# A change to a kernel

A Trainium2 kernel in raw Bass. Each change is traced through the code before it is run; then its result is given, and at the end why.

## The inputs

From the reference program:

~~~python
kernel_name = 'mk_adj_ffn_d1_adj_r2_0653f6'
~~~

The reference program's inputs, by name, type and shape:

~~~text
x: float32 [8, 1024, 128]
adj: float32 [8, 1024, 1024]
L0_gnn_w_se: float32 [3, 128]
L0_gnn_b_se: float32 [3]
L0_gnn_conv1_w: float32 [128, 128, 1]
L0_gnn_bn1_g: float32 [128]
L0_gnn_bn1_b: float32 [128]
L0_gnn_bn1_m: float32 [128]
L0_gnn_bn1_v: float32 [128]
L0_gnn_conv2_w: float32 [128, 128, 17]
L0_gnn_bn2_g: float32 [128]
L0_gnn_bn2_b: float32 [128]
L0_gnn_bn2_m: float32 [128]
L0_gnn_bn2_v: float32 [128]
L0_gnn_w_msg: float32 [128, 128]
L0_gnn_b_msg: float32 [128]
L0_gnn_w_ih: float32 [384, 256]
L0_gnn_b_ih: float32 [384]
L0_gnn_w_hh: float32 [384, 128]
L0_gnn_b_hh: float32 [384]
L0_ffn_attention_mask: float32 [8, 1, 1, 2048]
L0_ffn_wr: float32 [128, 1]
L0_ffn_br: float32 [1]
L0_ffn_w1: float32 [128, 512]
L0_ffn_b1: float32 [512]
L0_ffn_w2: float32 [512, 128]
L0_ffn_b2: float32 [128]
~~~

## The kernel

This version passes the check below. Parts that the changes do not touch are left out, as marked.

~~~python
from contextlib import ExitStack
import numpy as np
import concourse.bass as bass
from concourse import mybir
F32 = mybir.dt.float32
F32R = mybir.dt.float32r
BF16 = mybir.dt.bfloat16
U32, I32 = mybir.dt.uint32, mybir.dt.int32
ALU = mybir.AluOpType
ACT = mybir.ActivationFunctionType
P = 128
B = 8
N = 1024
T = N // P
D = 128
HALF = 512
NH = N // HALF
TH = HALF // P
K2 = 17
PAD = K2 // 2
HID = 4 * D
HT = HID // D
NU = T * NH
S = 3
EPS = 1e-5
KEEP = N // 2 - 1
NE, NA = 2, 4
NX = 4
ROW = 2 * D + 2
R_W, R_AT = 2 * D, 2 * D + 1
NXS = 7
LAG = 3
W_AT = 11
EARLY = {11: 0, 13: 1, 15: 2}
C_ID, C_TRI, C_MASK = 0, P, 2 * P
U_HI, U_LO, U_ONE, V_HI, V_LO, V_ONE = range(6)
N_CONST = 2 * P + 6
# ... lines 38 to 56 left out
V_WR = V_MSG + D
N_LOADED = V_WR + D
V_SC1, V_SC2, V_SH1, V_SH2, V_T1, V_T2, V_GB, V_NHB, V_EXP = (
    N_LOADED + k for k in (0, 1, 2, 3, 4, 5, 6, 8, 9))
N_VEC = V_EXP + T
W_C1, W_SE, W_MSG, W_IH = 0, D, 2 * D, 3 * D
W_HH, W_F1 = W_IH + 6 * D, W_IH + 9 * D
W_F2 = W_F1 + HID
N_W = W_F2 + HID
def rows_of_embedding(a):
    r = np.zeros((P,) + a.shape[1:], a.dtype)
    for q in range(4):
        for j in range(2):
            r[32 * q + S * j:32 * q + S * (j + 1)] = a
    return r
def lay_out(i):
# ... lines 73 to 78 left out
    vec = np.concatenate([np.stack(vecs, 1), np.tile(g["gnn_b_msg"], (P, 1)),
                          np.tile(g["ffn_wr"].T, (P, 1))], 1)
    ih = g["gnn_w_ih"].reshape(3, D, 2, D).transpose(3, 0, 2, 1).reshape(D, 6 * D)
    hh = g["gnn_w_hh"].reshape(3, D, D).transpose(2, 0, 1).reshape(D, 3 * D)
    f2 = g["ffn_w2"].reshape(HT, P, D).transpose(1, 0, 2).reshape(P, HT * D)
    wall = np.concatenate([g["gnn_conv1_w"][:, :, 0].T, rows_of_embedding(g["gnn_w_se"]).T,
                           g["gnn_w_msg"].T, ih, hh, g["ffn_w1"], f2], 1)
    conv2 = g["gnn_conv2_w"].transpose(1, 2, 0).reshape(D, K2 * D)
    return vec, wall, conv2
def build(nc, x, adj, vectors, weights, conv2_w, const, out):
    ctx = ExitStack()
    with ctx:
        def sb(name, shape, dt=F32):
            return ctx.enter_context(nc.sbuf_tensor(name, shape, dt))
        def bank(name):
            return ctx.enter_context(nc.psum_tensor(name, [P, HALF], F32))
        def sem(name):
            return ctx.enter_context(nc.semaphore(name))
        def f32(ap):
            return ap.bitcast(F32)
# ... lines 99 to 104 left out
        def col(k, n=1):
            return vec[:, k:k + n]
        bmsg = col(V_MSG, D)
        wr = col(V_WR, D)
        wall = sb("wall", [P, 2, N_W], F32R)
        wc2 = sb("wc2", [P, 2, K2 * D], F32R)
        def weight(at):
            return lambda k: wall[:, k, at:at + D]
        xall = sb("xall", [P, NX, T, D])
# ... lines 114 to 121 left out
        xT = sb("xT", [P, 2, N])
        xTH = sb("xTH", [P, 2, N], F32R)
        xTL = sb("xTL", [P, 2, N], F32R)
        wk = sb("wk", [P, N])
        hH = sb("hH", [P, N + 2 * PAD], F32R)
        hL = sb("hL", [P, N + 2 * PAD], F32R)
        sH = sb("sH", [P, N], F32R)
        sL = sb("sL", [P, N], F32R)
        U = sb("U", [P, N], F32R)
        V = sb("V", [P, N], F32R)
        xcH = sb("xcH", [P, N], F32R)
        xcL = sb("xcL", [P, N], F32R)
        nmH, nmL = sH, sL
        msgF = sb("msgF", [P, T, D])
        tr = sb("tr", [P, NH, HALF])
        tz = sb("tz", [P, NH, HALF])
        ga = sb("ga", [P, NH, HALF])
        gn = sb("gn", [P, NH, HALF])
        E = tr
        A = [tz[:, 0, :], tz[:, 1, :], ga[:, 0, :], ga[:, 1, :]]
        flat = adjb[:, :, :].rearrange("p t n -> p (t n)")
        raw_w, raw_c2 = flat[:, 0:N_W], flat[:, N_W:N_W + K2 * D]
        Xs = flat[:, 0:NXS * TH * ROW].rearrange("p (s c r) -> p s c r", s=NXS, c=TH)
        xflat = xall[:, :, :, :].rearrange("p s t d -> p (s t d)")
        g = [[xflat[:, j * HALF:(j + 1) * HALF] for j in range(HT)],
             [xflat[:, (HT + j) * HALF:(HT + j + 1) * HALF] for j in range(2)] + [xT[:, 0, half_] for half_ in
                                                                                  (slice(0, HALF), slice(HALF, N))]]
        Y = wk[:, :].rearrange("p (q n) -> p q n", q=2)
        O = xn[:, :, :].rearrange("p (q c) d -> p q c d", q=2)
        gH = [[t[:, half_] for t in (a, c) for half_ in (slice(0, HALF), slice(HALF, N))]
              for a, c in ((U, V), (xcH, xcL))]
        gL = [[t[:, half_] for t in (a, c) for half_ in (slice(0, HALF), slice(HALF, N))]
              for a, c in ((hH, hL), (sH, sL))]
        R = sb("R", [P, 2, T, ROW])
        W = sb("W", [P, N])
        junk = sb("junk", [P, 2, N + P], BF16)
        acc = sb("acc", [P, 3, T])
        wv = sb("wv", [P, T])
        ridx = sb("ridx", [P, 2, T], U32)
        sel = [nc.dram_tensor(f"sel{b}", (HALF, ROW), F32).ap() for b in range(B)]
        N_PARAM = 9
# ... lines 163 to 165 left out
        C0, C1 = bank("C0"), bank("C1")
        Db, Mb, Nb, Cb = (D0, D1), (M0, M1), (N0, N1), (C0, C1)
        w_in, c2_in, cst_in = sem("w_in"), sem("c2_in"), sem("cst_in")
# ... lines 169 to 173 left out
        wH_ok, wL_ok = sem("wH_ok"), sem("wL_ok")
        stats1, rstd_ok, xn_ok = sem("stats1"), sem("rstd_ok"), sem("xn_ok")
        mom1, mom2, agg = sem("mom1"), sem("mom2"), sem("agg")
        xT_ps, xT_ok, xTH_ok, xTL_ok = sem("xT_ps"), sem("xT_ok"), sem("xTH_ok"), sem("xTL_ok")
        c1_ps, h_ok, hH_ok, hL_ok = sem("c1_ps"), sem("h_ok"), sem("hH_ok"), sem("hL_ok")
        s_ps, s_ok, sH_ok, sL_ok = sem("s_ps"), sem("s_ok"), sem("sH_ok"), sem("sL_ok")
        UV0_ok, UV_ok = sem("UV0_ok"), sem("UV_ok")
        m_ps, mb_ok, msg_ok, c2_ok = sem("m_ps"), sem("mb_ok"), sem("msg_ok"), sem("c2_ok")
        st2, mo21, mo22, agg2, rstd2_ok = (sem("st2"), sem("mo21"), sem("mo22"), sem("agg2"),
                                           sem("rstd2_ok"))
        c2_ps, pre_ok, xcH_ok, xcL_ok = sem("c2_ps"), sem("pre_ok"), sem("xcH_ok"), sem("xcL_ok")
        d_ps, exp_ok, k_ps, A_ok, nm_ps = (sem("d_ps"), sem("exp_ok"), sem("k_ps"), sem("A_ok"),
                                           sem("nm_ps"))
        nmH_ok, nmL_ok = sem("nmH_ok"), sem("nmL_ok")
        gate_ps = sem("gate_ps")
        tr_ok, tz_ok, ga_ok, gn_ok = sem("tr_ok"), sem("tz_ok"), sem("ga_ok"), sem("gn_ok")
        q1_ok, q2_ok, d_ok, e_ok, o_ok = (sem("q1_ok"), sem("q2_ok"), sem("d_ok"), sem("e_ok"),
                                          sem("o_ok"))
# ... lines 192 to 194 left out
        wt_ps, W_ok, rank_ok, sum_ok, ridx_ok = (sem("wt_ps"), sem("W_ok"), sem("rank_ok"),
                                                 sem("sum_ok"), sem("ridx_ok"))
# ... lines 197 to 203 left out
        def wait(eng, s, b, per, k):
            v = b * per + k
            if not isinstance(v, int) or v > 0:
                eng.wait_ge(s, v)
        block = ctx.enter_context(nc.Block())
        def over_batches(eng, step):
            for b in range(B):
                step(b, b % 2, b == 0, b == B - 1)
        def tile(h, k):
            return slice(h * HALF + k * P, h * HALF + (k + 1) * P)
        def half(h):
            return slice(h * HALF, (h + 1) * HALF)
# ... lines 216 to 219 left out
        def scattered(q, b):
            wait_sel, wait_base = 16 * T * (b // 2), 16 * (b // 2)
            return (sel_out[q], wait_sel), (base_out[q], wait_base)
        PIECES = [(raw_w[:, 0:W_IH], wall[:, :, 0:W_IH]), (raw_c2, wc2[:, :, :]),
                  (raw_w[:, W_IH:], wall[:, :, W_IH:])]
        @block.sync
        def _(sp):
            def load_x(b):
                if b > 1:
                    sp.wait_ge(x_in[b % 2], 16 * (b // 2))
                sp.dma_start(xall[:, b % NX, :, :], x_v[b]).then_inc(x_in[b % 2], 16)
            def load_adj(b):
                if b == 0:
                    sp.wait_ge(wL_ok, len(PIECES))
                else:
                    sp.wait_ge(k_ps, NU * b)
                sp.dma_start(adjb[:, :, :], adj_v[b]).then_inc(adj_in, 16)
            def store_base(b):
                sp.wait_ge(base_ok, b + 1)
                if b > 1:
                    sp.wait_ge(base_out[b % 2], 16 * (b // 2))
                sp.dma_start(out_v[b], R[:, b % 2, :, D:2 * D]).then_inc(base_out[b % 2], 16)
            def load_sel(b):
                sp.wait_ge(sel_out[b % 2], 16 * T * (b // 2 + 1))
                if b >= NXS:
                    o_ = b - NXS
                    sp.wait_ge(out_done[o_ % 2], 16 * TH * (o_ // 2 + 1))
                sp.dma_start(Xs[:, b % NXS, :, :], sel[b].rearrange("(c p) r -> p c r", p=P)).then_inc(
                    sel_in[b % NXS], 16)
            for h, landed in ((0, x0_in), (1, x_in[0])):
                hs = slice(h * TH, (h + 1) * TH)
                sp.dma_start(xall[:, 0, hs, :], x_v[0][:, hs]).then_inc(landed, 16)
            sp.dma_start(cst[:, :], const).then_inc(cst_in, 16)
            sp.dma_start(vec[:, 0:N_LOADED], vectors).then_inc(vec_in, 16)
            sp.dma_start(raw_w, weights).then_inc(w_in, 16)
            sp.dma_start(raw_c2, conv2_w).then_inc(c2_in, 16)
            load_x(1)
            load_adj(0)
            for b in range(2, NX):
                load_x(b)
            for b in range(B):
                if b > 0:
                    store_base(b - 1)
                    if b + NX - 1 < B:
                        load_x(b + NX - 1)
                if b < B - 1:
                    load_adj(b + 1)
            sp.wait_ge(k_ps, NU * B)
            for b in range(NXS):
                load_sel(b)
            store_base(B - 1)
            for b in range(NXS, B):
                load_sel(b)
            for q in range(2):
                sp.wait_ge(base_out[q], 16 * (B // 2))
                sp.wait_ge(out_done[q], 16 * TH * (B // 2))
        @block.gpsimd
        def _(pool):
            nc.gpsimd.memset(col(V_EXP, T), -0.5).then_inc(prep_pool, 1)
            pool.wait_ge(prep_pool, 1)
            def inv_std(b):
                wait(pool, agg, b, 1, 1)
                nc.gpsimd.tensor_tensor(rstd[:, :], ve[:, :], col(V_EXP, T), ALU.pow).then_inc(rstd_ok, 1)
            def inv_std2(b):
                wait(pool, agg2, b, 1, 1)
                nc.gpsimd.tensor_tensor(rstd2[:, b, :], ve2[:, :], col(V_EXP, T), ALU.pow).then_inc(rstd2_ok, 1)
# ... lines 286 to 317 left out
                    nc.gpsimd.indirect_dma_start(
                        out_rows, bass.IndirectOffsetOnAxis(ap=at, axis=0), O[0:n, p, c, :], None,
                        bounds_check=B * N - 1, oob_is_err=False).then_inc(out_done[p], 16)
            def step(b, q, first, last):
                if not last:
                    inv_std(b + 1)
                if not first:
                    inv_std2(b - 1)
                    if b > 1:
                        rows_by_rank(b - 2, q)
                    row_numbers(b - 1, 1 - q)
                    base_rows(b - 1, 1 - q)
# ... lines 330 to 340 left out
            over_batches(pool, ffn_step)
        @block.scalar
        def _(act):
            def relu_conv1(b, q):
                for h in range(NH):
                    wait(act, c1_ps, b, NH, h + 1)
                    if h == 0:
                        wait(act, xcL_ok, b - 1, NH, NH)
                    nc.scalar.activation(wk[:, half(h)], Db[h][:, :], ACT.Relu, bias=col(V_SH1),
                                         scale=col(V_SC1)).then_inc(h_ok, 1)
                    if h == 0:
                        wait(act, c2_ps, b - 1, NH, NH)
                    nc.scalar.activation(hH[:, PAD + h * HALF:PAD + (h + 1) * HALF], Db[h][:, :], ACT.Relu,
                                         bias=col(V_SH1), scale=col(V_SC1)).then_inc(hH_ok, 1)
            def embed(b):
                for h in range(NH):
                    wait(act, s_ps, b, NH, h + 1)
                    wait(act, hL_ok, b, NH, h + 1)
                    nc.scalar.activation(wk[0:64, half(h)], Mb[h][0:64, :], ACT.Identity,
                                         bias=vec[0:64, V_BSE:V_BSE + 1]).then_inc(s_ok, 1)
                    nc.scalar.activation(wk[64:P, half(h)], Mb[h][64:P, :], ACT.Square,
                                         bias=vec[64:P, V_BSE:V_BSE + 1]).then_inc(s_ok, 1)
                wait(act, d_ps, b - 1, NU, NU)
                for h in range(NH):
                    wait(act, s_ok, b, 2 * NH, 2 * h + 2)
                    nc.scalar.activation(sH[:, half(h)], wk[:, half(h)], ACT.Copy).then_inc(sH_ok, 1)
                for h in range(NH):
                    hs = half(h)
                    wait(act, sH_ok, b, NH, h + 1)
                    nc.scalar.activation(U[:, hs], f32(sH[:, hs]), ACT.Identity, bias=mask(U_ONE),
                                         scale=mask(U_HI)).then_inc(UV0_ok, 1)
                    nc.scalar.activation(V[:, hs], f32(sH[:, hs]), ACT.Identity, bias=mask(V_ONE),
                                         scale=mask(V_HI)).then_inc(UV0_ok, 1)
            def relu_msg(b):
                for h in range(NH):
                    wait(act, mb_ok, b, NH, h + 1)
                    m = msgF[:, h * TH:(h + 1) * TH, :]
                    nc.scalar.activation(m, m, ACT.Relu).then_inc(msg_ok, 1)
            def bn2(b, h):
                wait(act, c2_ps, b, NH, h + 1)
                wait(act, sL_ok, b, NH, NH)
                nc.scalar.activation(wk[:, half(h)], Cb[h][:, :], ACT.Identity, bias=col(V_SH2),
                                     scale=col(V_SC2)).then_inc(c2_ok, 1)
            def conv_hi(b, h):
                wait(act, pre_ok, b, NH, h + 1)
                nc.scalar.activation(xcH[:, half(h)], wk[:, half(h)], ACT.Relu).then_inc(xcH_ok, 1)
            def row_of_weights(b, h, bank_):
                wait(act, wt_ps, b, NH, h + 1)
                nc.scalar.activation(W[:, half(h)], bank_[:, :], ACT.Copy).then_inc(W_ok, 1)
            def exps(b):
                for u in range(NU):
                    wait(act, d_ps, b, NU, u + 1)
                    wait(act, A_ok, b, NU, u + 1 - NE)
                    nc.scalar.activation(E[:, u % NE, :], Db[u % NH][:, :], ACT.Exp,
                                         scale=-1.0).then_inc(exp_ok, 1)
                    if u == 2:
                        conv_hi(b, 0)
                    if u == 4:
                        bn2(b, 1)
                    if u == 8:
                        conv_hi(b, 1)
                    if b > 0 and u in (W_AT + 1, W_AT + 2):
                        row_of_weights(b - 1, u - W_AT - 1, Cb[u - W_AT - 1])
            def copy_xT(b, q):
                for h in range(NH):
                    wait(act, xT_ps, b, NH, h + 1)
                    if h == 0:
                        wait(act, d_ok, b - 2, NH, NH)
                    nc.scalar.activation(xT[:, q, half(h)], Db[h][:, :], ACT.Copy).then_inc(xT_ok, 1)
                    nc.scalar.activation(xTH[:, q, half(h)], Db[h][:, :], ACT.Copy).then_inc(xTH_ok, 1)
# ... lines 411 to 424 left out
            def candidate(b, h):
                wait(act, q2_ok, b, NH, h + 1)
                wait(act, back_ps, b - 1, NH, NH)
                nc.scalar.activation(gn[:, h, :], ga[:, h, :], ACT.Tanh, bias=col(V_BIH + 2)).then_inc(gn_ok, 1)
            nc.scalar.preload_act_table(ACT.Exp)
            act.wait_ge(w_in, 16)
            for n, (raw, dst) in enumerate(PIECES):
                if n == 1:
                    copy_xT(0, 0)
                    act.wait_ge(c2_in, 16)
                nc.scalar.activation(dst[:, 0], raw, ACT.Copy).then_inc(wH_ok, 1)
            act.wait_ge(prep_dve, N_PARAM)
            def step(b, q, first, last):
                relu_conv1(b, q)
                if not first:
                    candidate(b - 1, 1)
                embed(b)
                relu_msg(b)
                bn2(b, 0)
                exps(b)
                if not last:
                    copy_xT(b + 1, 1 - q)
                hi_of_nmp(b)
                gates(b, 0)
                candidate(b, 0)
                gates(b, 1)
# ... lines 451 to 490 left out
        def _(dve):
            TS, TT, STT = nc.vector.tensor_scalar, nc.vector.tensor_tensor, nc.vector.scalar_tensor_tensor
# ... lines 493 to 510 left out
            def moments2(b):
                wait(dve, x1_ok, b, NH, NH)
                moments(b, mean2[:, b, :], ve2[:, :], st2, mo21, mo22, agg2)
            def normalise(b):
                wait(dve, rstd_ok, b, 1, 1)
                for t in range(T):
                    i = TS(xn[:, t, :], xall[:, b % NX, t, :], mean[:, t:t + 1], rstd[:, t:t + 1],
                           ALU.subtract, ALU.mult)
                    if t % TH == TH - 1:
                        i.then_inc(xn_ok, 1)
# ... lines 521 to 541 left out
            def lo_of_weights(n):
                raw, dst = PIECES[n]
                dve.wait_ge(wH_ok, n + 1)
                TT(dst[:, 1], raw, f32(dst[:, 0]), ALU.subtract).then_inc(wL_ok, 1)
            lo_of_weights(0)
            def zero_pads():
                nc.vector.memset(acc[:, 0, 0:1], 0.0)
                for hb in (hH, hL):
                    nc.vector.memset(f32(hb[:, 0:PAD]), 0.0)
                    i = nc.vector.memset(f32(hb[:, PAD + N:]), 0.0)
                i.then_inc(prep_dve, 1)
            zero_pads()
            def lo_of_xT(b, q):
                for h in range(NH):
                    wait(dve, xT_ok, b, NH, h + 1)
                    wait(dve, xTH_ok, b, NH, h + 1)
                    TT(xTL[:, q, half(h)], xT[:, q, half(h)], f32(xTH[:, q, half(h)]),
                       ALU.subtract).then_inc(xTL_ok, 1)
            def lo_of_h(b):
                for h in range(NH):
                    hs = slice(PAD + h * HALF, PAD + (h + 1) * HALF)
                    wait(dve, h_ok, b, NH, h + 1)
                    wait(dve, hH_ok, b, NH, h + 1)
                    TT(hL[:, hs], wk[:, half(h)], f32(hH[:, hs]), ALU.subtract).then_inc(hL_ok, 1)
            def new_gate(b, h):
                ni = D0 if h == 0 else N0
                wait(dve, tr_ok, b, NH, h + 1)
                STT(ga[:, h, :], tr[:, h, :], 1.0, ga[:, h, :], ALU.add, ALU.mult).then_inc(q1_ok, 1)
                wait(dve, q1_ok, b, NH, h + 1)
                wait(dve, gate_ps, b, 8, 4 * h + 4)
                TT(ga[:, h, :], ga[:, h, :], ni[:, :], ALU.add).then_inc(q2_ok, 1)
            def blend(b, h, q):
                wait(dve, gn_ok, b, NH, h + 1)
                TT(ga[:, h, :], xT[:, q, half(h)], gn[:, h, :], ALU.subtract).then_inc(d_ok, 1)
                wait(dve, d_ok, b, NH, h + 1)
                wait(dve, tz_ok, b, NH, h + 1)
                STT(ga[:, h, :], tz[:, h, :], 1.0, ga[:, h, :], ALU.add, ALU.mult).then_inc(e_ok, 1)
                wait(dve, e_ok, b, NH, h + 1)
                STT(gn[:, h, :], ga[:, h, :], 0.5, gn[:, h, :], ALU.mult, ALU.add).then_inc(o_ok, 1)
            def add_msg_bias(b):
                for h in range(NH):
                    wait(dve, m_ps, b, NH, h + 1)
                    if h == 0:
                        wait(dve, nm_ps, b - 1, NU, NU)
                    TT(msgF[:, h * TH:(h + 1) * TH, :], Db[h][:, :].rearrange("p (t d) -> p t d", t=TH),
                       bmsg.unsqueeze(1).broadcast_to([P, TH, D]), ALU.add).then_inc(mb_ok, 1)
            def distance_operands(b):
                for h in range(NH):
                    hs = half(h)
                    wait(dve, sH_ok, b, NH, h + 1)
                    TT(sL[:, hs], wk[:, hs], f32(sH[:, hs]), ALU.subtract).then_inc(sL_ok, 1)
                for h in range(NH):
                    hs = half(h)
                    wait(dve, sL_ok, b, NH, h + 1)
                    wait(dve, UV0_ok, b, 2 * NH, 2 * h + 2)
                    STT(U[:, hs], f32(sL[:, hs]), mask(U_LO), f32(U[:, hs]), ALU.mult, ALU.add).then_inc(UV_ok, 1)
                    STT(V[:, hs], f32(sL[:, hs]), mask(V_LO), f32(V[:, hs]), ALU.mult, ALU.add).then_inc(UV_ok, 1)
            def state_to_nodes(b, bank_):
                for h in range(NH):
                    wait(dve, back_ps, b, NH, h + 1)
                    xs = xall[:, b % NX, h * TH:(h + 1) * TH, :]
                    TT(xs, xs, bank_[h][:, :].rearrange("p (t d) -> p t d", t=TH), ALU.add).then_inc(x1_ok, 1)
            def conv_pre(b, h, q):
                hs = half(h)
                wait(dve, c2_ok, b, NH, h + 1)
                TT(wk[:, hs], wk[:, hs], xT[:, q, hs], ALU.add).then_inc(pre_ok, 1)
            def conv_lo(b, h):
                hs = half(h)
                wait(dve, xcH_ok, b, NH, h + 1)
                STT(xcL[:, hs], wk[:, hs], 0.0, f32(xcH[:, hs]), ALU.max, ALU.subtract).then_inc(xcL_ok, 1)
            def weigh(b, u):
                wait(dve, exp_ok, b, NU, u + 1)
                wait(dve, k_ps, b, NU, u + 1)
                wait(dve, nm_ps, b, NU, u + 1 - NA)
                TT(A[u % NA], E[:, u % NE, :], Mb[u % NH][:, :], ALU.mult).then_inc(A_ok, 1)
            def lo_of_nmp(b):
                for h in range(NH):
                    wait(dve, nmH_ok, b, NH, h + 1)
# ... lines 620 to 656 left out
            def indices(b, q):
# ... lines 658 to 660 left out
                if b > 1:
                    dve.wait_ge(sel_out[q], 16 * T * (b // 2))
                TT(ridx[:, q, :], acc[:, 0, :], acc[:, 1, :], ALU.add).then_inc(ridx_ok, 1)
            lo_of_xT(0, 0)
            lo_of_weights(1)
            def step(b, q, first, last):
                lo_of_h(b)
                if not first:
                    new_gate(b - 1, 1)
                add_msg_bias(b)
                if first:
                    lo_of_weights(2)
                else:
                    blend(b - 1, 1, 1 - q)
                distance_operands(b)
                if b > 1:
                    for t in (5, 6, 7):
                        rank(b - 2, q, t)
                    indices(b - 2, q)
                if not last:
                    dve.wait_ge(x_in[1 - q], (b + q) * 8 + 16)
                    moments1(b + 1)
                if not first:
                    state_to_nodes(b - 1, Nb)
                if not last:
                    normalise(b + 1)
                if not first:
                    moments2(b - 1)
                conv_pre(b, 0, q)
                for u in range(NU):
                    weigh(b, u)
                    if u == 4:
                        conv_lo(b, 0)
                    if u == 6:
                        conv_pre(b, 1, q)
                    if u == 9:
                        conv_lo(b, 1)
                    if not first:
                        if u < 4:
                            normalise2(b - 1, 1 - q, (2 * u, 2 * u + 1))
                        if u == 5:
                            products(b - 1, 1 - q, 0)
                        if u == 7:
                            products(b - 1, 1 - q, 1)
                        if u == 8:
                            node_weights(b - 1, 1 - q)
                        if u == NU - 1:
                            rank(b - 1, 1 - q, 0)
                lo_of_nmp(b)
                if not last:
                    lo_of_xT(b + 1, 1 - q)
                if not first:
                    rank(b - 1, 1 - q, 1)
                    rank(b - 1, 1 - q, 2)
                new_gate(b, 0)
                if not first:
                    rank(b - 1, 1 - q, 3)
                blend(b, 0, q)
                if not first:
                    rank(b - 1, 1 - q, 4)
# ... lines 721 to 772 left out
        def _(pe):
            MM, TR = nc.tensor.matmul, nc.tensor.transpose
            def three(out_, wgt, hi, lo, start, stop):
                MM(out_, wgt(0), hi, start=start, stop=False)
                MM(out_, wgt(0), lo, start=False, stop=False)
                return MM(out_, wgt(1), hi, start=False, stop=stop)
# ... lines 779 to 784 left out
            def conv1(b, q):
                wait(pe, q2_ok, b - 1, NH, 1)
                for h in range(NH):
                    wait(pe, xTL_ok, b, NH, h + 1)
                    three(Db[h][:, :], weight(W_C1), xTH[:, q, half(h)], xTL[:, q, half(h)],
                          True, True).then_inc(c1_ps, 1)
            def embedding(b, q):
                wait(pe, tz_ok, b - 1, NH, 1)
                for h in range(NH):
                    three(Mb[h][:, :], weight(W_SE), xTH[:, q, half(h)], xTL[:, q, half(h)],
                          True, True).then_inc(s_ps, 1)
            def messages(b, q):
                for h in range(NH):
                    wait(pe, h_ok, b, NH, h + 1)
                    wait(pe, hH_ok, b, NH, h + 1)
                    for k in range(TH):
                        o_ = Db[h][:, k * P:(k + 1) * P]
                        xh, xl = xTH[:, q, tile(h, k)], xTL[:, q, tile(h, k)]
                        MM(o_, xh, weight(W_MSG)(0), start=True, stop=False)
                        MM(o_, xh, weight(W_MSG)(1), start=False, stop=False)
                        i = MM(o_, xl, weight(W_MSG)(0), start=False, stop=True)
                    i.then_inc(m_ps, 1)
            def conv2(b, h):
                if isinstance(b, int) and b == 0:
                    pe.wait_ge(wL_ok, 2)
                wait(pe, hL_ok, b, NH, NH)
                if h == 0:
                    wait(pe, tz_ok, b - 1, NH, 2)
                for k in range(K2):
                    if h == 1 and k in EARLY:
                        front(b, EARLY[k])
                    a = slice(h * HALF + k, h * HALF + k + HALF)
                    i = three(Cb[h][:, :], lambda w: wc2[:, w, k * D:(k + 1) * D], hH[:, a], hL[:, a], k == 0, k == K2 - 1)
                i.then_inc(c2_ps, 1)
            def state_back(b, bank_):
                for h in range(NH):
                    wait(pe, o_ok, b, NH, NH)
                    for k in range(TH):
                        i = TR(bank_[h][:, k * P:(k + 1) * P], gn[:, h, k * P:(k + 1) * P], ident)
                    i.then_inc(back_ps, 1)
            def row_of_weights(b, q, h, bank_):
                wait(pe, w_ok, b, 1, 1)
                for k in range(TH):
                    w = R[:, q, h * TH + k, R_W:R_W + 1]
                    i = TR(bank_[:, k * P:(k + 1) * P], w.broadcast_to([P, P]), ident)
                i.then_inc(wt_ps, 1)
            def front(b, u):
                t, h = divmod(u, NH)
                if u == 0:
                    wait(pe, UV_ok, b, 2 * NH, 2 * NH)
                    wait(pe, adj_in, b, 16, 16)
                    wait(pe, msg_ok, b, NH, NH)
                    wait(pe, s_ok, b, 2 * NH, 2 * NH)
                if u >= NH:
                    wait(pe, exp_ok, b, NU, u + 1 - NH)
                MM(Db[h][:, :], U[:, t * P:(t + 1) * P], V[:, half(h)], start=True, stop=True).then_inc(d_ps, 1)
                if u >= NH:
                    wait(pe, A_ok, b, NU, u + 1 - NH)
                for k in range(TH):
                    i = TR(Mb[h][:, k * P:(k + 1) * P], adjb[:, h * TH + k, t * P:(t + 1) * P], ident)
                i.then_inc(k_ps, 1)
            def adjacency(b, q, last):
                wait(pe, x1_ok, b - 1, NH, NH)
                for u in range(LAG, NU + LAG):
                    if u < NU:
                        front(b, u)
                    if b > 0 and u == W_AT + 1:
                        wait(pe, c2_ok, b, NH, NH)
                        for h in range(NH):
                            row_of_weights(b - 1, 1 - q, h, Cb[h])
                    if u == NU + 1 and not last:
# ... lines 856 to 861 left out
            def gru(b, h, q):
                r, z, ni, nh = (M0, M1, D0, D1) if h == 0 else (C0, C1, N0, N1)
                hs = half(h)
                X = (xTH[:, q, hs], xTL[:, q, hs])
                XC = (xcH[:, hs], xcL[:, hs])
                NM = (nmH[:, hs], nmL[:, hs])
                def wi(gate, part):
                    return weight(W_IH + (2 * gate + part) * D)
                def wh(gate):
                    return weight(W_HH + gate * D)
                if isinstance(b, int) and b == 0:
                    pe.wait_ge(wL_ok, len(PIECES))
                if h == 0:
                    wait(pe, A_ok, b, NU, NU)
                else:
                    wait(pe, W_ok, b - 1, NH, NH)
                wait(pe, xcL_ok, b, NH, h + 1)
                three(r[:, :], wh(0), *X, True, False)
                three(r[:, :], wi(0, 0), *XC, False, False)
                three(z[:, :], wh(1), *X, True, False)
                three(z[:, :], wi(1, 0), *XC, False, False)
                return r, z, ni, nh, X, XC, NM, wi, wh
# ... lines 884 to 901 left out
            def step(b, q, first, last):
                conv1(b, q)
                embedding(b, q)
                messages(b, q)
                conv2(b, 0)
                if not first:
                    state_back(b - 1, Nb)
                conv2(b, 1)
                adjacency(b, q, last)
                for h in range(NH):
                    gru_rest(b, h, q, gru(b, h, q), last)
# ... lines 913 to 974 left out
def kernel(**inputs):
# ... lines 976 to 982 left out
    for name, a in given.items():
        a = np.ascontiguousarray(a)
        arrays[f"in_{name}"] = a
        args.append(nc.dram_tensor(f"in_{name}", a.shape, mybir.dt.from_np(a.dtype), kind="ExternalInput").ap())
    args.append(nc.dram_tensor("out_0", (B, N, D), F32, kind="ExternalOutput").ap())
# ... lines 988 to 991 left out
~~~

## The check

Each version is built for the chip and then run in the instruction-level simulator with its race detector on. The run must end, and the outputs must be finite and agree with the reference within bounds. A version can fail by a data race, a semaphore race, a deadlock, NaN or inf, wrong values, a read of memory that it has not written, or a refusal by the build. The simulator fills memory that was never written with NaN and refuses most reads of bytes that still belong to an earlier tile.

## Change 1, to the kernel above

~~~diff
--- before.py
+++ after.py
@@ -17,7 +17,11 @@
 NH = N // HALF
 TH = HALF // P
 K2 = 17
+KO = K2 // 2
+KE = KO + 1
 PAD = K2 // 2
+PH = PAD // 2
+LP = HALF + PAD
 HID = 4 * D
 HT = HID // D
 NU = T * NH
@@ -31,7 +35,8 @@
 NXS = 7
 LAG = 3
 W_AT = 11
-EARLY = {11: 0, 13: 1, 15: 2}
+SPLIT = 4
+EARLY = {3: 0, 5: 1, 7: 2}
 C_ID, C_TRI, C_MASK = 0, P, 2 * P
 U_HI, U_LO, U_ONE, V_HI, V_LO, V_ONE = range(6)
 N_CONST = 2 * P + 6
@@ -83,7 +88,8 @@
     f2 = g["ffn_w2"].reshape(HT, P, D).transpose(1, 0, 2).reshape(P, HT * D)
     wall = np.concatenate([g["gnn_conv1_w"][:, :, 0].T, rows_of_embedding(g["gnn_w_se"]).T,
                            g["gnn_w_msg"].T, ih, hh, g["ffn_w1"], f2], 1)
-    conv2 = g["gnn_conv2_w"].transpose(1, 2, 0).reshape(D, K2 * D)
+    taps = g["gnn_conv2_w"].transpose(1, 2, 0)
+    conv2 = np.concatenate([taps[:, 0::2], taps[:, 1::2]], 1).reshape(D, K2 * D)
     return vec, wall, conv2
 def build(nc, x, adj, vectors, weights, conv2_w, const, out):
     ctx = ExitStack()
@@ -107,7 +113,7 @@
         bmsg = col(V_MSG, D)
         wr = col(V_WR, D)
         wall = sb("wall", [P, 2, N_W], F32R)
-        wc2 = sb("wc2", [P, 2, K2 * D], F32R)
+        wc2 = sb("wc2", [P, 2, (KO + K2) * D], F32R)
         def weight(at):
             return lambda k: wall[:, k, at:at + D]
         xall = sb("xall", [P, NX, T, D])
@@ -123,14 +129,15 @@
         xTH = sb("xTH", [P, 2, N], F32R)
         xTL = sb("xTL", [P, 2, N], F32R)
         wk = sb("wk", [P, N])
-        hH = sb("hH", [P, N + 2 * PAD], F32R)
-        hL = sb("hL", [P, N + 2 * PAD], F32R)
+        hab = sb("hab", [P, 2, LP])
+        bH = sb("bH", [P, LP], F32R)
+        bL = sb("bL", [P, LP], F32R)
+        ef = sb("ef", [P, 4, LP], F32R)
         sH = sb("sH", [P, N], F32R)
         sL = sb("sL", [P, N], F32R)
         U = sb("U", [P, N], F32R)
         V = sb("V", [P, N], F32R)
-        xcH = sb("xcH", [P, N], F32R)
-        xcL = sb("xcL", [P, N], F32R)
+        xc = ef[:, :, PH:PH + HALF]
         nmH, nmL = sH, sL
         msgF = sb("msgF", [P, T, D])
         tr = sb("tr", [P, NH, HALF])
@@ -141,6 +148,7 @@
         A = [tz[:, 0, :], tz[:, 1, :], ga[:, 0, :], ga[:, 1, :]]
         flat = adjb[:, :, :].rearrange("p t n -> p (t n)")
         raw_w, raw_c2 = flat[:, 0:N_W], flat[:, N_W:N_W + K2 * D]
+        raw_s = flat[:, N_W + K2 * D:N_W + (K2 + KO) * D]
         Xs = flat[:, 0:NXS * TH * ROW].rearrange("p (s c r) -> p s c r", s=NXS, c=TH)
         xflat = xall[:, :, :, :].rearrange("p s t d -> p (s t d)")
         g = [[xflat[:, j * HALF:(j + 1) * HALF] for j in range(HT)],
@@ -148,13 +156,16 @@
                                                                                   (slice(0, HALF), slice(HALF, N))]]
         Y = wk[:, :].rearrange("p (q n) -> p q n", q=2)
         O = xn[:, :, :].rearrange("p (q c) d -> p q c d", q=2)
-        gH = [[t[:, half_] for t in (a, c) for half_ in (slice(0, HALF), slice(HALF, N))]
-              for a, c in ((U, V), (xcH, xcL))]
-        gL = [[t[:, half_] for t in (a, c) for half_ in (slice(0, HALF), slice(HALF, N))]
-              for a, c in ((hH, hL), (sH, sL))]
+        gH = [[t[:, half_] for t in (U, V) for half_ in (slice(0, HALF), slice(HALF, N))],
+              [xc[:, j, :] for j in range(HT)]]
+        gL = [[t[:, 1, half_] for t in (xTH, xTL) for half_ in (slice(0, HALF), slice(HALF, N))],
+              [t[:, half_] for t in (sH, sL) for half_ in (slice(0, HALF), slice(HALF, N))]]
         R = sb("R", [P, 2, T, ROW])
         W = sb("W", [P, N])
         junk = sb("junk", [P, 2, N + P], BF16)
+        efF = junk[:, :, :].rearrange("p k n -> p (k n)").bitcast(F32)
+        eF, fF = efF[:, 0:HALF], efF[:, HALF:N + 1]
+        G1 = tz[:, 0, :]
         acc = sb("acc", [P, 3, T])
         wv = sb("wv", [P, T])
         ridx = sb("ridx", [P, 2, T], U32)
@@ -175,13 +186,16 @@
         stats1, rstd_ok, xn_ok = sem("stats1"), sem("rstd_ok"), sem("xn_ok")
         mom1, mom2, agg = sem("mom1"), sem("mom2"), sem("agg")
         xT_ps, xT_ok, xTH_ok, xTL_ok = sem("xT_ps"), sem("xT_ok"), sem("xTH_ok"), sem("xTL_ok")
-        c1_ps, h_ok, hH_ok, hL_ok = sem("c1_ps"), sem("h_ok"), sem("hH_ok"), sem("hL_ok")
+        sum_w = sem("sum_w")
+        c1_ps, ab_ok, bH_ok, bL_ok = sem("c1_ps"), sem("ab_ok"), sem("bH_ok"), sem("bL_ok")
+        ef_ok, efH_ok, efL_ok = sem("ef_ok"), sem("efH_ok"), sem("efL_ok")
+        g1_ps, g1_ok, pre_ok, y2_ok = sem("g1_ps"), sem("g1_ok"), sem("pre_ok"), sem("y2_ok")
         s_ps, s_ok, sH_ok, sL_ok = sem("s_ps"), sem("s_ok"), sem("sH_ok"), sem("sL_ok")
         UV0_ok, UV_ok = sem("UV0_ok"), sem("UV_ok")
-        m_ps, mb_ok, msg_ok, c2_ok = sem("m_ps"), sem("mb_ok"), sem("msg_ok"), sem("c2_ok")
+        m_ps, mb_ok, msg_ok = sem("m_ps"), sem("mb_ok"), sem("msg_ok")
         st2, mo21, mo22, agg2, rstd2_ok = (sem("st2"), sem("mo21"), sem("mo22"), sem("agg2"),
                                            sem("rstd2_ok"))
-        c2_ps, pre_ok, xcH_ok, xcL_ok = sem("c2_ps"), sem("pre_ok"), sem("xcH_ok"), sem("xcL_ok")
+        c2_ps, xcH_ok, xcL_ok = sem("c2_ps"), sem("xcH_ok"), sem("xcL_ok")
         d_ps, exp_ok, k_ps, A_ok, nm_ps = (sem("d_ps"), sem("exp_ok"), sem("k_ps"), sem("A_ok"),
                                            sem("nm_ps"))
         nmH_ok, nmL_ok = sem("nmH_ok"), sem("nmL_ok")
@@ -220,8 +234,14 @@
         def scattered(q, b):
             wait_sel, wait_base = 16 * T * (b // 2), 16 * (b // 2)
             return (sel_out[q], wait_sel), (base_out[q], wait_base)
-        PIECES = [(raw_w[:, 0:W_IH], wall[:, :, 0:W_IH]), (raw_c2, wc2[:, :, :]),
-                  (raw_w[:, W_IH:], wall[:, :, W_IH:])]
+        PIECES = [(raw_w[:, 0:W_IH], wall[:, :, 0:W_IH]), (raw_c2, wc2[:, :, KO * D:]),
+                  (raw_s, wc2[:, :, 0:KO * D]), (raw_w[:, W_IH:], wall[:, :, W_IH:])]
+        def parity(ap, k):
+            return ap.rearrange("p (m two) -> p two m", two=2)[:, k, :]
+        def xc_parity(k, p):
+            return ef[:, k:k + 2, PH:PH + HALF].rearrange("p h (m two) -> p h two m", two=2)[:, :, p, :]
+        def in_halves(ap):
+            return ap.rearrange("p (h m) -> p h m", h=NH)
         @block.sync
         def _(sp):
             def load_x(b):
@@ -318,9 +338,25 @@
                     nc.gpsimd.indirect_dma_start(
                         out_rows, bass.IndirectOffsetOnAxis(ap=at, axis=0), O[0:n, p, c, :], None,
                         bounds_check=B * N - 1, oob_is_err=False).then_inc(out_done[p], 16)
+            def differences(b):
+                wait(pool, ab_ok, b, NH, NH)
+                if b > 1:
+                    pool.wait_ge(rank_ok, T * (b - 2) + T - 3)
+                a, bb = hab[:, 0, :], hab[:, 1, :]
+                nc.gpsimd.tensor_tensor(eF, a[:, PH:PH + HALF], bb[:, PH:PH + HALF],
+                                        ALU.subtract).then_inc(ef_ok, 1)
+                nc.gpsimd.tensor_tensor(fF, a[:, PH:PH + HALF + 1], bb[:, PH - 1:PH + HALF],
+                                        ALU.subtract).then_inc(ef_ok, 1)
+            def residual(b, q):
+                wait(pool, g1_ok, b, 1, 1)
+                wait(pool, sL_ok, b, NH, NH)
+                for k in range(2):
+                    nc.gpsimd.tensor_tensor(wk[:, half(k)], G1, parity(xT[:, q, :], k), ALU.add).then_inc(pre_ok, 1)
             def step(b, q, first, last):
+                differences(b)
                 if not last:
                     inv_std(b + 1)
+                residual(b, q)
                 if not first:
                     inv_std2(b - 1)
                     if b > 1:
@@ -341,21 +377,24 @@
             over_batches(pool, ffn_step)
         @block.scalar
         def _(act):
-            def relu_conv1(b, q):
-                for h in range(NH):
+            def relu_conv1(b):
+                for h in range(NH):
+                    at = slice(PH + h * HALF // 2, PH + (h + 1) * HALF // 2)
                     wait(act, c1_ps, b, NH, h + 1)
+                    nc.scalar.activation(hab[:, :, at], Db[h][:, :].rearrange("p (m two) -> p two m", two=2),
+                                         ACT.Relu, bias=col(V_SH1), scale=col(V_SC1)).then_inc(ab_ok, 1)
+                    nc.scalar.activation(bH[:, at], parity(Db[h][:, :], 1), ACT.Relu, bias=col(V_SH1),
+                                         scale=col(V_SC1)).then_inc(bH_ok, 1)
+            def hi_of_differences(b):
+                wait(act, ef_ok, b, 2, 1)
+                nc.scalar.activation(ef[:, 0, PH:PH + HALF], eF, ACT.Copy).then_inc(efH_ok, 1)
+                wait(act, ef_ok, b, 2, 2)
+                nc.scalar.activation(ef[:, 1, PH - 1:PH + HALF], fF, ACT.Copy).then_inc(efH_ok, 1)
+            def embed(b):
+                for h in range(NH):
+                    wait(act, s_ps, b, NH, h + 1)
                     if h == 0:
-                        wait(act, xcL_ok, b - 1, NH, NH)
-                    nc.scalar.activation(wk[:, half(h)], Db[h][:, :], ACT.Relu, bias=col(V_SH1),
-                                         scale=col(V_SC1)).then_inc(h_ok, 1)
-                    if h == 0:
-                        wait(act, c2_ps, b - 1, NH, NH)
-                    nc.scalar.activation(hH[:, PAD + h * HALF:PAD + (h + 1) * HALF], Db[h][:, :], ACT.Relu,
-                                         bias=col(V_SH1), scale=col(V_SC1)).then_inc(hH_ok, 1)
-            def embed(b):
-                for h in range(NH):
-                    wait(act, s_ps, b, NH, h + 1)
-                    wait(act, hL_ok, b, NH, h + 1)
+                        wait(act, xcL_ok, b - 1, 2, 2)
                     nc.scalar.activation(wk[0:64, half(h)], Mb[h][0:64, :], ACT.Identity,
                                          bias=vec[0:64, V_BSE:V_BSE + 1]).then_inc(s_ok, 1)
                     nc.scalar.activation(wk[64:P, half(h)], Mb[h][64:P, :], ACT.Square,
@@ -376,14 +415,14 @@
                     wait(act, mb_ok, b, NH, h + 1)
                     m = msgF[:, h * TH:(h + 1) * TH, :]
                     nc.scalar.activation(m, m, ACT.Relu).then_inc(msg_ok, 1)
-            def bn2(b, h):
-                wait(act, c2_ps, b, NH, h + 1)
-                wait(act, sL_ok, b, NH, NH)
-                nc.scalar.activation(wk[:, half(h)], Cb[h][:, :], ACT.Identity, bias=col(V_SH2),
-                                     scale=col(V_SC2)).then_inc(c2_ok, 1)
-            def conv_hi(b, h):
-                wait(act, pre_ok, b, NH, h + 1)
-                nc.scalar.activation(xcH[:, half(h)], wk[:, half(h)], ACT.Relu).then_inc(xcH_ok, 1)
+            def common_part(b):
+                wait(act, g1_ps, b, 1, 1)
+                wait(act, e_ok, b - 1, NH, 1)
+                nc.scalar.activation(G1, C0[:, :], ACT.Identity, bias=col(V_SH2), scale=col(V_SC2)).then_inc(g1_ok, 1)
+            def conv_hi(b, k):
+                wait(act, y2_ok, b, 2, k + 1)
+                wait(act, c2_ps, b, 2, 2)
+                nc.scalar.activation(xc_parity(0, k), in_halves(wk[:, half(k)]), ACT.Relu).then_inc(xcH_ok, 1)
             def row_of_weights(b, h, bank_):
                 wait(act, wt_ps, b, NH, h + 1)
                 nc.scalar.activation(W[:, half(h)], bank_[:, :], ACT.Copy).then_inc(W_ok, 1)
@@ -393,11 +432,9 @@
                     wait(act, A_ok, b, NU, u + 1 - NE)
                     nc.scalar.activation(E[:, u % NE, :], Db[u % NH][:, :], ACT.Exp,
                                          scale=-1.0).then_inc(exp_ok, 1)
-                    if u == 2:
+                    if u == 4:
                         conv_hi(b, 0)
-                    if u == 4:
-                        bn2(b, 1)
-                    if u == 8:
+                    if u == 6:
                         conv_hi(b, 1)
                     if b > 0 and u in (W_AT + 1, W_AT + 2):
                         row_of_weights(b - 1, u - W_AT - 1, Cb[u - W_AT - 1])
@@ -432,15 +469,18 @@
                 if n == 1:
                     copy_xT(0, 0)
                     act.wait_ge(c2_in, 16)
+                if n == 2:
+                    act.wait_ge(sum_w, 1)
                 nc.scalar.activation(dst[:, 0], raw, ACT.Copy).then_inc(wH_ok, 1)
             act.wait_ge(prep_dve, N_PARAM)
             def step(b, q, first, last):
-                relu_conv1(b, q)
+                relu_conv1(b)
                 if not first:
                     candidate(b - 1, 1)
+                hi_of_differences(b)
                 embed(b)
                 relu_msg(b)
-                bn2(b, 0)
+                common_part(b)
                 exps(b)
                 if not last:
                     copy_xT(b + 1, 1 - q)
@@ -546,9 +586,10 @@
             lo_of_weights(0)
             def zero_pads():
                 nc.vector.memset(acc[:, 0, 0:1], 0.0)
-                for hb in (hH, hL):
-                    nc.vector.memset(f32(hb[:, 0:PAD]), 0.0)
-                    i = nc.vector.memset(f32(hb[:, PAD + N:]), 0.0)
+                for hb in (f32(bH[:, :]), f32(bL[:, :]), hab[:, 0, :], hab[:, 1, :],
+                           *(f32(ef[:, k, :]) for k in range(4))):
+                    nc.vector.memset(hb[:, 0:PH], 0.0)
+                    i = nc.vector.memset(hb[:, PH + HALF:], 0.0)
                 i.then_inc(prep_dve, 1)
             zero_pads()
             def lo_of_xT(b, q):
@@ -557,12 +598,16 @@
                     wait(dve, xTH_ok, b, NH, h + 1)
                     TT(xTL[:, q, half(h)], xT[:, q, half(h)], f32(xTH[:, q, half(h)]),
                        ALU.subtract).then_inc(xTL_ok, 1)
-            def lo_of_h(b):
-                for h in range(NH):
-                    hs = slice(PAD + h * HALF, PAD + (h + 1) * HALF)
-                    wait(dve, h_ok, b, NH, h + 1)
-                    wait(dve, hH_ok, b, NH, h + 1)
-                    TT(hL[:, hs], wk[:, half(h)], f32(hH[:, hs]), ALU.subtract).then_inc(hL_ok, 1)
+            def lo_of_b(b):
+                wait(dve, ab_ok, b, NH, NH)
+                wait(dve, bH_ok, b, NH, NH)
+                at = slice(PH, PH + HALF)
+                TT(bL[:, at], hab[:, 1, at], f32(bH[:, at]), ALU.subtract).then_inc(bL_ok, 1)
+            def lo_of_differences(b):
+                wait(dve, efH_ok, b, 2, 1)
+                TT(ef[:, 2, PH:PH + HALF], eF, f32(ef[:, 0, PH:PH + HALF]), ALU.subtract).then_inc(efL_ok, 1)
+                wait(dve, efH_ok, b, 2, 2)
+                TT(ef[:, 3, PH - 1:PH + HALF], fF, f32(ef[:, 1, PH - 1:PH + HALF]), ALU.subtract).then_inc(efL_ok, 1)
             def new_gate(b, h):
                 ni = D0 if h == 0 else N0
                 wait(dve, tr_ok, b, NH, h + 1)
@@ -601,14 +646,15 @@
                     wait(dve, back_ps, b, NH, h + 1)
                     xs = xall[:, b % NX, h * TH:(h + 1) * TH, :]
                     TT(xs, xs, bank_[h][:, :].rearrange("p (t d) -> p t d", t=TH), ALU.add).then_inc(x1_ok, 1)
-            def conv_pre(b, h, q):
-                hs = half(h)
-                wait(dve, c2_ok, b, NH, h + 1)
-                TT(wk[:, hs], wk[:, hs], xT[:, q, hs], ALU.add).then_inc(pre_ok, 1)
-            def conv_lo(b, h):
-                hs = half(h)
-                wait(dve, xcH_ok, b, NH, h + 1)
-                STT(xcL[:, hs], wk[:, hs], 0.0, f32(xcH[:, hs]), ALU.max, ALU.subtract).then_inc(xcL_ok, 1)
+            def conv_sum(b, k):
+                wait(dve, c2_ps, b, 2, k + 1)
+                wait(dve, pre_ok, b, 2, k + 1)
+                hs = half(k)
+                STT(wk[:, hs], (C1, C0)[k][:, :], col(V_SC2), wk[:, hs], ALU.mult, ALU.add).then_inc(y2_ok, 1)
+            def conv_lo(b, k):
+                wait(dve, xcH_ok, b, 2, k + 1)
+                STT(xc_parity(2, k), in_halves(wk[:, half(k)]), 0.0, f32(xc_parity(0, k)), ALU.max,
+                    ALU.subtract).then_inc(xcL_ok, 1)
             def weigh(b, u):
                 wait(dve, exp_ok, b, NU, u + 1)
                 wait(dve, k_ps, b, NU, u + 1)
@@ -662,16 +708,21 @@
                     dve.wait_ge(sel_out[q], 16 * T * (b // 2))
                 TT(ridx[:, q, :], acc[:, 0, :], acc[:, 1, :], ALU.add).then_inc(ridx_ok, 1)
             lo_of_xT(0, 0)
+            dve.wait_ge(c2_in, 16)
+            TT(raw_s, raw_c2[:, 0:KO * D], raw_c2[:, KE * D:], ALU.add).then_inc(sum_w, 1)
             lo_of_weights(1)
+            lo_of_weights(2)
             def step(b, q, first, last):
-                lo_of_h(b)
                 if not first:
                     new_gate(b - 1, 1)
+                lo_of_b(b)
                 add_msg_bias(b)
                 if first:
-                    lo_of_weights(2)
+                    lo_of_differences(b)
+                    lo_of_weights(3)
                 else:
                     blend(b - 1, 1, 1 - q)
+                    lo_of_differences(b)
                 distance_operands(b)
                 if b > 1:
                     for t in (5, 6, 7):
@@ -686,13 +737,13 @@
                     normalise(b + 1)
                 if not first:
                     moments2(b - 1)
-                conv_pre(b, 0, q)
+                conv_sum(b, 0)
                 for u in range(NU):
                     weigh(b, u)
-                    if u == 4:
+                    if u == 2:
+                        conv_sum(b, 1)
+                    if u == 6:
                         conv_lo(b, 0)
-                    if u == 6:
-                        conv_pre(b, 1, q)
                     if u == 9:
                         conv_lo(b, 1)
                     if not first:
@@ -795,8 +846,8 @@
                           True, True).then_inc(s_ps, 1)
             def messages(b, q):
                 for h in range(NH):
-                    wait(pe, h_ok, b, NH, h + 1)
-                    wait(pe, hH_ok, b, NH, h + 1)
+                    wait(pe, ab_ok, b, NH, h + 1)
+                    wait(pe, bH_ok, b, NH, h + 1)
                     for k in range(TH):
                         o_ = Db[h][:, k * P:(k + 1) * P]
                         xh, xl = xTH[:, q, tile(h, k)], xTL[:, q, tile(h, k)]
@@ -804,17 +855,31 @@
                         MM(o_, xh, weight(W_MSG)(1), start=False, stop=False)
                         i = MM(o_, xl, weight(W_MSG)(0), start=False, stop=True)
                     i.then_inc(m_ps, 1)
-            def conv2(b, h):
-                if isinstance(b, int) and b == 0:
-                    pe.wait_ge(wL_ok, 2)
-                wait(pe, hL_ok, b, NH, NH)
-                if h == 0:
-                    wait(pe, tz_ok, b - 1, NH, 2)
-                for k in range(K2):
-                    if h == 1 and k in EARLY:
+            def conv_taps(bank_, at, hi, lo, ks, start, stop):
+                for k in ks:
+                    cols = slice(k, k + HALF)
+                    w = at if k < KO else KO
+                    i = three(bank_, lambda v: wc2[:, v, (w + k) * D:(w + k + 1) * D], hi[:, cols], lo[:, cols],
+                              start and k == ks[0], stop and k == ks[-1])
+                return i
+            def conv_common(b):
+                if b == 0:
+                    pe.wait_ge(wL_ok, 3)
+                wait(pe, bL_ok, b, 1, 1)
+                wait(pe, tz_ok, b - 1, NH, 2)
+                conv_taps(C0[:, :], 0, bH, bL, range(KE), True, True).then_inc(g1_ps, 1)
+            def conv_even(b, ks):
+                wait(pe, efL_ok, b, 2, 1)
+                i = conv_taps(C1[:, :], KO, ef[:, 0, :], ef[:, 2, :], ks, ks[0] == 0, ks[-1] == KO)
+                if ks[-1] == KO:
+                    i.then_inc(c2_ps, 1)
+            def conv_odd(b):
+                wait(pe, g1_ok, b, 1, 1)
+                wait(pe, efL_ok, b, 2, 2)
+                for k in range(KO):
+                    if k in EARLY:
                         front(b, EARLY[k])
-                    a = slice(h * HALF + k, h * HALF + k + HALF)
-                    i = three(Cb[h][:, :], lambda w: wc2[:, w, k * D:(k + 1) * D], hH[:, a], hL[:, a], k == 0, k == K2 - 1)
+                    i = conv_taps(C0[:, :], KO + KE, ef[:, 1, :], ef[:, 3, :], (k,), k == 0, k == KO - 1)
                 i.then_inc(c2_ps, 1)
             def state_back(b, bank_):
                 for h in range(NH):
@@ -849,7 +914,7 @@
                     if u < NU:
                         front(b, u)
                     if b > 0 and u == W_AT + 1:
-                        wait(pe, c2_ok, b, NH, NH)
+                        wait(pe, y2_ok, b, 2, 2)
                         for h in range(NH):
                             row_of_weights(b - 1, 1 - q, h, Cb[h])
                     if u == NU + 1 and not last:
@@ -863,7 +928,7 @@
                 r, z, ni, nh = (M0, M1, D0, D1) if h == 0 else (C0, C1, N0, N1)
                 hs = half(h)
                 X = (xTH[:, q, hs], xTL[:, q, hs])
-                XC = (xcH[:, hs], xcL[:, hs])
+                XC = (xc[:, h, :], xc[:, 2 + h, :])
                 NM = (nmH[:, hs], nmL[:, hs])
                 def wi(gate, part):
                     return weight(W_IH + (2 * gate + part) * D)
@@ -875,7 +940,7 @@
                     wait(pe, A_ok, b, NU, NU)
                 else:
                     wait(pe, W_ok, b - 1, NH, NH)
-                wait(pe, xcL_ok, b, NH, h + 1)
+                wait(pe, xcL_ok, b, 2, 2)
                 three(r[:, :], wh(0), *X, True, False)
                 three(r[:, :], wi(0, 0), *XC, False, False)
                 three(z[:, :], wh(1), *X, True, False)
@@ -903,10 +968,12 @@
                 conv1(b, q)
                 embedding(b, q)
                 messages(b, q)
-                conv2(b, 0)
+                conv_common(b)
+                conv_even(b, range(0, SPLIT))
                 if not first:
                     state_back(b - 1, Nb)
-                conv2(b, 1)
+                conv_even(b, range(SPLIT, KE))
+                conv_odd(b)
                 adjacency(b, q, last)
                 for h in range(NH):
                     gru_rest(b, h, q, gru(b, h, q), last)
~~~

### Trace

1. The hunks in order.
- Constants: KO=8, KE=9, PH=4, LP=520, and EARLY becomes {3:0, 5:1, 7:2}.
- `lay_out`: taps are regrouped as 9 even, then 8 odd.
- `wc2`: 25·D columns per plane.
- Buffers: hH, hL, xcH and xcL are replaced by hab, bH, bL and ef, with `xc` a view of ef.
- Aliases: raw_s lies in adjb, gH and gL are remapped, eF and fF lie in junk, and G1 lies in `tz[:, 0, :]`.
- Semaphores: sum_w, ab_ok, bH_ok, bL_ok, ef_ok, efH_ok, efL_ok, g1_ps, g1_ok and y2_ok are added. h_ok, hH_ok, hL_ok and c2_ok go.
- PIECES: four entries.
- Pool: `differences` and `residual` are added.
- ACT: relu_conv1, hi_of_differences, embed's wait, common_part, conv_hi.
- DVE: zero_pads, lo_of_b, lo_of_differences, conv_sum, conv_lo, the sum into raw_s.
- PE: conv_common (C0), conv_even (C1), conv_odd (C0). The adjacency and gru waits change.

2. Is the arithmetic right? With a[m]=h[2m] and b[m]=h[2m+1], y[2m] = Σ(we+wo)b[m+j-4] + Σwe(a-b)[m+j-4]. Also y[2m+1] = the same common sum + Σwo(a[m+j-3]-b[m+j-4]).
- `fF` holds f[0..512] and lands at column PH-1=3, so f[m+j-3] sits at column m+j, which is the slice start k. e[m+j-4] also sits at m+j.
- The weight blocks are sum 0..7, even 8..16, odd 17..24. The common part at k=8 takes w=KO and block 16, even tap 8. Even uses 8+k and odd uses 17+k.
- conv_sum takes C1 for even and C0 for odd. The values agree.

3. Do the spaces fit? raw_s ends at (20+17+8)·128=5760 of adjb's 8192 columns. eF and fF need 1025 floats, and junk holds 2·1152·2 B = 1152 floats. The activation buffers grow by 128 bytes per partition and wc2 by 8192. The full SBUF total cannot be formed, because declarations are left out.

4. Does startup order raw_s? DVE waits `c2_in`, writes raw_s and increments sum_w. ACT waits sum_w at n=2, and lo_of_weights(2) waits wH_ok 3. DVE reaches the sum after lo_of_xT(0,0), which needs the ACT copy at n=1, issued before ACT waits on sum_w. There is no cycle. load_adj(0) waits wL_ok at len(PIECES)=4, so raw bytes are not overwritten early. conv_common waits 3 and gru waits 4.

5. Removed waits: can relu_conv1(b+1) overwrite hab or bH while batch b reads them? c1_ps(b+1) comes from PE after its batch b matmuls, which waited bL_ok and efL_ok. Those follow lo_of_b, Pool's differences and ACT's copies. The Trainium skill states that matmuls complete in program order, so c1_ps covers bH's readers too. This closes.

6. Is ef safe as both difference and xc storage? conv_hi waits `c2_ps, b, 2, 2`, so all even and odd taps have finished before xc is written. conv_lo waits xcH_ok. hi_of_differences(b+1) follows c1_ps(b+1), which follows gru(b)'s printed matmuls. Column 3 of plane 1 is rewritten each batch, and the other pads keep their zeros.

7. Is junk safe? Pool's differences(b) for b>1 waits rank_ok 8(b-2)+5; at b=2 that is 5, the ranks t=0..4 of batch 0 issued in step 1. Ranks 5,6,7 come in step b after lo_of_differences(b), which waited both efH_ok. The count fits if rank increments once per call; rank's body is left out.

8. wk: embed(b) waits xcL_ok of b-1 at 2, after the last readers. residual(b) waits sL_ok at NH, after the sH copy and the sL subtraction have read wk. conv_sum then waits pre_ok per half. Each half of wk is ordered.

9. G1 is `tz[:, 0, :]`, and `A = [tz[:, 0, :], ...]` makes the same bytes A[0]. Writers and readers in batch b, up to weigh(b,0)'s write, are as follows.
- ACT common_part writes G1 after g1_ps and after e_ok of b-1 at 1, so blend(b-1,0) has read tz0.
- Pool residual reads G1 twice, k=0 into wk[0:512] with pre_ok → 2b+1, and k=1 into wk[512:1024] with pre_ok → 2b+2.
- DVE weigh(b,0) writes `A[u % NA]` = A[0].

Does anything hold weigh(b,0) until the k=1 read is over?

10. Run batch 0 by hand. Pool waits g1_ok≥1 and sL_ok≥2, then issues k=0 and k=1. On DVE, `conv_sum(b, 0)` waits c2_ps≥1 and `pre_ok`≥1, met by k=0 alone. Then comes weigh(0,0): exp_ok≥1, k_ps≥1, and nm_ps with 1-4=-3, so no wait. conv_sum(b,1), the only wait for pre_ok≥2, stands at `if u == 2`, after weigh u=0, 1 and 2.

11. Could exp_ok or k_ps carry the order indirectly? exp u=0 needs d_ps 1, from front(0,0) inside conv_odd at k=3. PE has waited g1_ok, efL_ok, UV_ok, adj_in, msg_ok and s_ok. None follows residual's k=1; efL_ok traces to Pool's differences, issued before residual. ACT's exps waits d_ps and an older A_ok. rstd_ok comes from inv_std(b+1), also before residual on Pool. normalise2's rstd2_ok would come after residual, but it is reached only after weigh(b,0). No printed chain reaches the k=1 instruction.

12. Check a middle batch, b=3. conv_sum waits pre_ok≥7 while k=1 supplies 8. weigh(3,0) waits exp_ok≥49, k_ps≥49 and nm_ps≥45, a slot from batch 2. x1_ok and back_ps concern batch 2's state. Batch 7 is alike, with 15 against 16. Pool queue order does not help, because the wait is on k=0's completion while k=1 may still be streaming tz0. So a Pool read and a DVE write of the same SBUF bytes are unordered in every batch.

13. Remaining places. C0 is rewritten by conv_odd only after g1_ok, and row_of_weights waits y2_ok 2 before reusing C0 and C1. PE's first even taps wait efL_ok; DVE supplies it after blend(b-1,1), whose inputs precede state_back, so no cycle appears. Pool's residual sits ahead of inv_std2(b-1), and its g1_ok needs only conv_common and relu_msg. The gH and gL remaps serve left-out FFN code and are not judged.

14. Weighing: values and the printed waits for startup, junk, ef and wk hold up. The fault is the alias G1 = A[0], guarded only for residual's first half before weigh(b,0) overwrites it. It stands from batch 0 on, whatever the timing, so the race detector is expected to report it. Wrong values would need the overwrite to win in time, which is less sure. The forecast is a data race.

Verdict before the run: it fails with a data race (chance of passing: 7 in 100).

### Result

The version failed with a data race.

~~~text
RaceCondition: Single-core race (core 0)
WRITE(tz) without proper synchronization with prior op READ(tz) which is Pool instruction #16, but this WRITE is only synchronized with Pool instructions through #15.
Prior Instruction I-152 :  PL TensorTensor out=[dt.float32@wk_set+512:[[1024, 128], [1, 512]]] in=[dt.float32@tz_set:[[1024, 128], [1, 512]], dt.float32@xT_set+1:[[2048, 128], [2, 512]]] op=AluOpType.add  update:S[pre_ok]++1
Current Instruction I-1972 : DVE TensorTensor wait:S[k_ps]>=1 out=[dt.float32@tz_set:[[1024, 128], [1, 512]]] in=[dt.float32@tr_set:[[1024, 128], [1, 512]], dt.float32@M0_set:[[512, 128], [1, 512]]] op=AluOpType.mult  update:S[A_ok]++1
~~~

## Trying a fix

Steps 9 and 10 found this fault: I-152, Pool #16, is `residual`'s k=1 add into wk+512, and I-1972 is `weigh(0, 0)` writing `A[0]`. `conv_sum(b, 0)` covers Pool only through #15, so it must wait for both `pre_ok` increments.

~~~diff
--- before.py
+++ after.py
@@ -649,5 +649,5 @@
             def conv_sum(b, k):
                 wait(dve, c2_ps, b, 2, k + 1)
-                wait(dve, pre_ok, b, 2, k + 1)
+                wait(dve, pre_ok, b, 2, 2)
                 hs = half(k)
                 STT(wk[:, hs], (C1, C0)[k][:, :], col(V_SC2), wk[:, hs], ALU.mult, ALU.add).then_inc(y2_ok, 1)
~~~

Both `pre_ok` increments are now awaited by `conv_sum(b, 0)`, ahead of `weigh(b, 0)`, in every batch. Pool issues k=1 right after k=0, and its inputs need only `g1_ok` and `sL_ok`, both produced earlier, so no cycle appears. No count or space changes. The remaining risk is a second fault in a later batch or in the left-out FFN code behind the new `gH` and `gL`. Chance of passing: 77 in 100.

The patched version passed the check.

The run confirms that the race is gone and that no further fault stops this check; the patched version was not run on a chip. The forecast's "No count or space changes" holds for space and for the increments only: the count that `conv_sum(b, 0)` waits for rises from 2b+1 to 2b+2. The patch cures the fault but adds more order than needed: `conv_sum(b, 0)` touches only the first half of wk, and it gives up its overlap with the k=1 add. The same wait between `conv_sum(b, 0)` and `weigh(b, 0)` would order only the overwrite.

## Why change 1 failed

The deciding rule is in the code and the message: a wait met by one instruction's increment does not cover the next instruction on that queue.

Before the change the batch norm result went to wk, no G1 existed, and `conv_pre` added the residual on DVE, so no Pool instruction read tz there.

A chip is exposed too. The Trainium skill's architecture page says engines run in parallel and unsynchronized access to shared memory is a real hazard. The second half of the residual could take weighed adjacency values if DVE got there first; not run.

The trace in hindsight. Steps 9 to 12 decided it. The message shows batch 0 only, and the later batches follow from the code.

Step 13 is false in "its g1_ok needs only conv_common and relu_msg". `common_part` also waits `e_ok, b - 1, NH, 1`, as step 9 itself says, and ACT issues `hi_of_differences` and `embed` before it. The finding does not depend on this.

Step 6 is false in "the other pads keep their zeros": `lo_of_differences` also rewrites column 3 of plane 3, through `ef[:, 3, PH - 1:PH + HALF]`. That is the low part of the same difference, so the values stay right.

Step 7 assumed one `rank_ok` increment per call of `rank`, whose body is left out. Step 11 relied on `normalise2`, left out, for where `rstd2_ok` is waited on. The patched version, differing only in the count that `conv_sum(b, 0)` waits for, settles the doubts on SBUF space, wk, ef, junk and the FFN remaps for this check.

To carry over. When a temporary is aliased onto a ring slot and read by several instructions of another engine, check that the slot's next writer is ordered after every one of those reads, directly or through a chain of waits, and not only after the first. Check also that the wait which gives this order is issued before that write.
